# Rescheduling the attention layer's batch pipeline: softmax stages and tile lags moved earlier across four engines

A Trainium2 kernel in raw Bass, reviewed for correctness before it was run.

## The reference

~~~python
import numpy as np
import jax
import jax.numpy as jnp
def _softmax(x, axis=-1):
    return jax.nn.softmax(x, axis=axis)
def _gelu(x):
    return jax.nn.gelu(x, approximate=True)
def _silu(x):
    return jax.nn.silu(x)
def _sigmoid(x):
    return jax.nn.sigmoid(x)
def _layernorm(x, axis=-1, eps=1e-05):
    m = jnp.mean(x, axis=axis, keepdims=True)
    v = jnp.var(x, axis=axis, keepdims=True)
    return (x - m) / jnp.sqrt(v + eps)
def _scatter_add(tgt, idx, src, axis=0):
    return tgt.at[idx].add(src)
def _segment_sum(src, seg, n):
    return jax.ops.segment_sum(src, seg, n)
kernel_name = 'mk_gnn_preln_d2_gnn_r32_3b4506'
def setup_inputs(seed: int=0):
    np.random.seed(seed)
    _w = jnp.asarray
    def _rec_inputs():
        import jax
        import jax.numpy as jnp
        _gk = jax.random.key(seed)
        x = -0.0003713 + 1 * jax.random.normal(jax.random.fold_in(_gk, 1), (50000, 256), jnp.float32)
        src = jax.random.randint(jax.random.fold_in(_gk, 2), (50000,), 0, 50000, jnp.int32)
        dst = jax.random.randint(jax.random.fold_in(_gk, 3), (50000,), 0, 50000, jnp.int32)
        _o = jnp.argsort(dst, stable=True)
        src = src[_o]
        dst = dst[_o]
        edge_attr_64 = -9.77346e-05 + 0.999888 * jax.random.normal(jax.random.fold_in(_gk, 12), (50000, 64), jnp.float32)
        return (x, src, dst, edge_attr_64)
    x, src, dst, edge_attr_64 = _rec_inputs()
    def _L0_gnn_setup():
        import jax, jax.numpy as jnp
        import numpy as np
        N_NODES = 50000
        N_EDGES = 25000
        IN_FEATS = 256
        HIDDEN = 256
        def _sage_conv(x, src, dst, Wl, bl, Wr):
            msg = x[src]
            agg = jax.ops.segment_sum(msg, dst, num_segments=N_NODES)
            cnt = jax.ops.segment_sum(jnp.ones((src.shape[0],), dtype=x.dtype), dst, num_segments=N_NODES)
            mean = agg / jnp.maximum(cnt, 1.0)[:, None]
            return mean @ Wl.T + bl + x @ Wr.T
        key = jax.random.key(seed)
        ks = jax.random.split(key, 8)
        x = jax.random.normal(ks[0], (N_NODES, IN_FEATS), dtype=jnp.float32)
        edge_index = jax.random.randint(ks[1], (2, N_EDGES), 0, N_NODES, dtype=jnp.int32)
        s = 1.0 / np.sqrt(IN_FEATS)
        W1l = jax.random.uniform(ks[2], (HIDDEN, IN_FEATS), minval=-s, maxval=s, dtype=jnp.float32)
        b1 = jax.random.uniform(ks[3], (HIDDEN,), minval=-s, maxval=s, dtype=jnp.float32)
        W1r = jax.random.uniform(ks[4], (HIDDEN, IN_FEATS), minval=-s, maxval=s, dtype=jnp.float32)
        s2 = 1.0 / np.sqrt(HIDDEN)
        W2l = jax.random.uniform(ks[5], (HIDDEN, HIDDEN), minval=-s2, maxval=s2, dtype=jnp.float32)
        b2 = jax.random.uniform(ks[6], (HIDDEN,), minval=-s2, maxval=s2, dtype=jnp.float32)
        W2r = jax.random.uniform(ks[7], (HIDDEN, HIDDEN), minval=-s2, maxval=s2, dtype=jnp.float32)
        return {'x': x, 'edge_index': edge_index, 'W1l': W1l, 'b1': b1, 'W1r': W1r, 'W2l': W2l, 'b2': b2, 'W2r': W2r}
    _L0_gnn_all = _L0_gnn_setup()
    _L0_gnn_in = {k: v for k, v in _L0_gnn_all.items() if k in ('W1l', 'b1', 'W1r', 'W2l', 'b2', 'W2r')}
    del _L0_gnn_all
    def _L1_gnn_setup():
        import jax, jax.numpy as jnp
        import numpy as np
        ALPHA = 0.2
        key = jax.random.key(seed)
        ks = jax.random.split(key, 6)
        N, E, F_IN, F_OUT, E_DIM = (50000, 25000, 256, 256, 64)
        h = jax.random.normal(ks[0], (N, F_IN), dtype=jnp.float32)
        e_feat = jax.random.normal(ks[1], (E, E_DIM), dtype=jnp.float32)
        W = jax.random.normal(ks[2], (F_OUT, F_IN), dtype=jnp.float32) * (1.0 / np.sqrt(F_IN))
        A = jax.random.normal(ks[3], (1, 2 * F_OUT + E_DIM), dtype=jnp.float32) * 0.05
        src = jax.random.randint(ks[4], (E,), 0, N, dtype=jnp.int32)
        dst = jax.random.randint(ks[5], (E,), 0, N, dtype=jnp.int32)
        return {'h': h, 'e_feat': e_feat, 'W': W, 'A': A, 'src': src, 'dst': dst}
    _L1_gnn_all = _L1_gnn_setup()
    _L1_gnn_in = {k: v for k, v in _L1_gnn_all.items() if k in ('W', 'A')}
    del _L1_gnn_all
    return {'x': x, 'src': src, 'dst': dst, 'edge_attr_64': edge_attr_64, 'L0_gnn_W1l': _L0_gnn_in['W1l'], 'L0_gnn_b1': _L0_gnn_in['b1'], 'L0_gnn_W1r': _L0_gnn_in['W1r'], 'L0_gnn_W2l': _L0_gnn_in['W2l'], 'L0_gnn_b2': _L0_gnn_in['b2'], 'L0_gnn_W2r': _L0_gnn_in['W2r'], 'L1_gnn_W': _L1_gnn_in['W'], 'L1_gnn_A': _L1_gnn_in['A']}
def reference(x, src, dst, edge_attr_64, L0_gnn_W1l, L0_gnn_b1, L0_gnn_W1r, L0_gnn_W2l, L0_gnn_b2, L0_gnn_W2r, L1_gnn_W, L1_gnn_A):
    import jax
    import jax.numpy as jnp
    def _L0_gnn_ref(x, edge_index, W1l, b1, W1r, W2l, b2, W2r):
        import jax, jax.numpy as jnp
        import numpy as np
        N_NODES = 50000
        N_EDGES = 25000
        IN_FEATS = 256
        HIDDEN = 256
        def _sage_conv(x, src, dst, Wl, bl, Wr):
            msg = x[src]
            agg = jax.ops.segment_sum(msg, dst, num_segments=N_NODES)
            cnt = jax.ops.segment_sum(jnp.ones((src.shape[0],), dtype=x.dtype), dst, num_segments=N_NODES)
            mean = agg / jnp.maximum(cnt, 1.0)[:, None]
            return mean @ Wl.T + bl + x @ Wr.T
        src, dst = (edge_index[0], edge_index[1])
        h = jax.nn.relu(_sage_conv(x, src, dst, W1l, b1, W1r))
        out = _sage_conv(h, src, dst, W2l, b2, W2r)
        return out
    def _L1_gnn_ref(h, e_feat, W, A, src, dst):
        import jax, jax.numpy as jnp
        import numpy as np
        ALPHA = 0.2
        N = h.shape[0]
        F_OUT = W.shape[0]
        z = h @ W.T
        z_src = z[src]
        z_dst = z[dst]
        a_src, a_dst, a_e = (A[0, :F_OUT], A[0, F_OUT:2 * F_OUT], A[0, 2 * F_OUT:])
        logits = z_src @ a_src + z_dst @ a_dst + e_feat @ a_e
        e = jax.nn.leaky_relu(logits, ALPHA)
        m = jax.ops.segment_max(e, dst, num_segments=N)
        ex = jnp.exp(e - m[dst])
        denom = jax.ops.segment_sum(ex, dst, num_segments=N)
        alpha = ex / denom[dst]
        h_out = jax.ops.segment_sum(alpha[:, None] * z_src, dst, num_segments=N)
        return h_out
    edge_index = jnp.stack([src, dst])
    h = jnp.maximum(_layernorm(x, axis=-1), 0.0)
    x = x + _L0_gnn_ref(h, edge_index, L0_gnn_W1l, L0_gnn_b1, L0_gnn_W1r, L0_gnn_W2l, L0_gnn_b2, L0_gnn_W2r)
    h = jnp.maximum(_layernorm(x, axis=-1), 0.0)
    x = x + _L1_gnn_ref(h, edge_attr_64, L1_gnn_W, L1_gnn_A, src, dst)
    return x
_drawn_inputs = setup_inputs
def setup_inputs(seed=0):
    import zlib
    import numpy as np
    out = dict(_drawn_inputs(seed))
    spreads = {}
    factors = {'L0_gnn_b1': 3.333}
    for name, (base, spread) in spreads.items():
        noise = np.random.default_rng([zlib.crc32(name.encode()), seed]).standard_normal(out[name].shape)
        drawn = base * np.exp(spread * noise) if base else spread * noise
        out[name] = jnp.asarray(drawn.astype(out[name].dtype))
    for name, factor in factors.items():
        out[name] = (out[name] * factor).astype(out[name].dtype)
    return out
~~~

## The kernel before

This version passed the check below.

Parts that the change does not touch are left out, as marked.

~~~python
from contextlib import ExitStack
import numpy as np
import concourse.bass as bass
from concourse import mybir
F32 = mybir.dt.float32
F32R = mybir.dt.float32r
BF16 = mybir.dt.bfloat16
I32 = mybir.dt.int32
ALU = mybir.AluOpType
ACT = mybir.ActivationFunctionType
AX_X = mybir.AxisListType.X
P = 128
QT = 4
U = 2
BT = U * QT
NB = 4
SLOTS = 5
PAIRS = [(b + h, b) for b in range(QT) for h in range(2)]
WIN = SLOTS * P
CH = 16
KCH = WIN // CH
FRONT = P
LN_G = 5
PAD_DST = 52000
SKIP = 1.0e6
BIG = 1.0e30
EPS = 1e-5
ALPHA = 0.2
LQ = 17
# ... lines 30 to 61 left out
def gnn_program(nc, x, src, dst, edge_attr, W1l, b1, W1r, W2l, b2, W2r, W, A, out):
    N, D = x.shape
    E = src.shape[0]
    ED = edge_attr.shape[1]
    H = D // P
    NT = (N + P - 1) // P
    TAIL = N - (NT - 1) * P
    NP = NT * P
    EC = (E + P - 1) // P
    ETAIL = E - (EC - 1) * P
    EB = 4
    NG = (NT + QT - 1) // QT
    LAST = NG * QT * P
    WPAIR = 2 * P + 1
    NBAT = NG // U
    PADS = 1200
    SR = (FRONT + E + PADS) // CH
    FC = (E + PADS) // CH
    FB = (FC + 511) // 512
    LB = (NT - 1) // LN_G
# ... lines 82 to 85 left out
    with ctx:
        def sb(name, shape, dt=F32):
            return ctx.enter_context(nc.sbuf_tensor(name, shape, dt))
        def sem(name):
            return ctx.enter_context(nc.semaphore(name))
        def dram(name, shape, dt=F32):
            return nc.dram_tensor(name, shape, dt, kind="Internal")
# ... lines 93 to 228 left out
        psA = [ctx.enter_context(nc.psum_tensor(f"psA{j}", [P, 512], F32)) for j in range(2)]
        psB = [ctx.enter_context(nc.psum_tensor(f"psB{j}", [P, 512], F32)) for j in range(4)]
        psX = ctx.enter_context(nc.psum_tensor("psX", [P, 512], F32))
        psY = ctx.enter_context(nc.psum_tensor("psY", [P, 512], F32))
# ... lines 233 to 315 left out
        L = [Layer(k) for k in range(3)]
# ... lines 317 to 346 left out
        a_row = sem("a_row")
        a_chain = sem("a_chain")
        a_exp = sem("a_exp")
        a_cols = sem("a_cols")
# ... lines 351 to 369 left out
        GDV = 17
# ... lines 371 to 489 left out
        def layer_sync(sp, k):
# ... lines 491 to 515 left out
            def body(T):
# ... lines 517 to 520 left out
                Z = T.at(-4 - d)
# ... lines 522 to 621 left out
        def layer_scalar(act, k):
            y = L[k]
            d = int(k == 1)
            def split(T):
                G = T.at(QT)
# ... lines 627 to 678 left out
        def layer_vector(dve, k):
            y = L[k]
            def split(T):
                G = T.at(QT)
# ... lines 683 to 765 left out
        def ln_sync(sp):
# ... lines 767 to 773 left out
            def body(T):
                B = T.at(-1)
# ... lines 776 to 788 left out
        def ln_vector(dve):
# ... lines 790 to 794 left out
            def body(T):
                B = T.at(-1)
# ... lines 797 to 805 left out
                C, Z = T.at(-2), T.at(-3)
# ... lines 807 to 861 left out
        def ln_scalar(act):
# ... lines 863 to 868 left out
            def body(T):
                B, C, Z = T.at(-1), T.at(-2), T.at(-3)
                for a in range(LN_G):
                    if C.real and a < ln_rows(C)[0]:
                        n = C.t * LN_G + a
                        act.wait_ge(ln_tp, n + 1)
                        if a >= 2 or C.after(1):
                            act.wait_ge(ln_dense, n - 1)
                        par = (C.j * LN_G + a) % 2
                        nc.scalar.activation(T_hi[:, par, :], psT[par][:, 0:D], ACT.Copy).then_inc(ln_hi, 1)
                    if a == 0 and Z.real:
                        copy_z(Z, ln_rows(Z)[0] - 1)
                    if a and C.real and a < ln_rows(C)[0]:
                        copy_z(C, a - 1)
                    if a == 0 and B.real:
                        act.wait_ge(ln_scale, B.t + 1)
                        if B.after(2):
                            act.wait_ge(ln_tp, (B.t - 1) * LN_G)
                    for b in ((0, 1), (2, 3), (4,), (), ())[a]:
                        if B.real and b < ln_rows(B)[0]:
                            g, n = ln_rows(B)
                            nc.scalar.activation(ln_h[0:n, B.j, b, :], ln_x[0:n, B.j, b, :], ACT.Relu,
                                                 bias=ln_nm[0:n, B.j, b:b + 1], scale=ln_rs[0:n, B.j, b:b + 1])\
                                .then_inc(ln_done, 1)
                if T.real:
                    g, n = ln_rows(T)
                    act.wait_ge(ln_aggr, T.t + 1)
                    nc.scalar.activation(ln_sd[0:n, T.j, 0:g], ln_mv[0:n, T.j, 0:g, 1], ACT.Sqrt,
                                         bias=eps[0:n, 0:1]).then_inc(ln_std, 1)
            act.wait_ge(s_const, 1)
            drive(act, Step, LB + 1, 2, body, flush=3, peel=2)
        AR, AQ = 125, 10
        AN = E // AR // AQ
        ALINKS = ED.bit_length()
        assert AR * AQ * AN == E and AN % 2 == 0
        def attr_pool(pool):
            by_part = edge_attr.rearrange("(p c) d -> p c d", p=AR)
            def load(q, j):
                nc.gpsimd.dma_start(ea[0:AR, j, :, :], by_part[:, bass.ds(q * AQ, AQ), :]).then_inc(a_ea[j], 16)
            def step(i, j, q, more):
                pool.wait_ge(a_ea[j], 16 * (i + 1))
                nc.gpsimd.tensor_tensor(ea_p[0:AR, j, :, :], ea[0:AR, j, :, :],
                                        a_edge[0:AR, :].unsqueeze(1).to_broadcast([AR, AQ, ED]),
                                        ALU.mult).then_inc(a_dv, 1)
                n, w = 1, ED // 2
                while w:
                    pool.wait_ge(a_dv, ALINKS * q + n)
                    if w == 1:
                        pool.sem_inc(s_turn, 1)
                    to = ea_p[0:AR, j, :, 0:w] if w > 1 else attr_l[0:AR, bass.ds(q * AQ, AQ)].unsqueeze(2)
                    nc.gpsimd.tensor_tensor(to, ea_p[0:AR, j, :, 0:w], ea_p[0:AR, j, :, w:2 * w],
                                            ALU.add).then_inc(a_dv, 1)
                    n, w = n + 1, w // 2
                assert n == ALINKS
                if more:
                    load(q + 2, j)
            pool.wait_ge(s_w, 16 * 9)
            for j in range(2):
                load(j, j)
            with pool.Fori(0, AN // 2 - 1) as i:
                for j in range(2):
                    step(i, j, 2 * i + j, True)
            for j in range(2):
                step(AN // 2 - 1, j, AN - 2 + j, False)
            pool.drain().then_inc(a_dv, 1)
            pool.wait_ge(a_dv, ALINKS * AN + 1)
            lin = attr_tab[:, :].rearrange("r c -> (r c)")
            nc.gpsimd.dma_start(lin[FRONT:FRONT + E].rearrange("(p c) -> p c", p=AR), attr_l[0:AR, :])\
                .then_inc(a_st, 16)
            nc.gpsimd.dma_start(lin[0:FRONT].rearrange("(p c) -> p c", p=16), zeros[0:16, 0:FRONT // 16])\
                .then_inc(a_st, 16)
            nc.gpsimd.dma_start(lin[FRONT + E:SR * CH].rearrange("(p c) -> p c", p=16),
                                zeros[0:16, 0:PADS // 16]).then_inc(a_st, 16)
            pool.wait_ge(a_st, 48)
            windows_of(pool, attr_tab, attr_w, a_win)
        def windows_of(pool, tab, buf, s):
            last_chunk = pool.to_reg(SR - 1)
            for c in range(KCH):
                nc.gpsimd.indirect_dma_start(
                    out=buf[:, c * CH:(c + 1) * CH], out_offset=None, in_=tab[:, :],
                    in_offset=bass.IndirectOffsetOnAxis(ap=chunk[:, c:c + 1], axis=0),
                    bounds_check=last_chunk, oob_is_err=False).then_inc(s, 16)
        LN = EC // LQ
        LDV = 3
        def rows_of_edges(sp, lin, buf, s):
            full = (EC - 1) // P * P
            sp.dma_start(buf[:, 0:full // P, :],
                         lin[0:full * P].rearrange("(b p c) -> p b c", p=P, c=P)).then_inc(s, 16)
            sp.dma_start(buf[0:EC - 1 - full, full // P, :],
                         lin[full * P:(EC - 1) * P].rearrange("(p c) -> p c", c=P)).then_inc(s, 16)
            sp.dma_start(buf[EC - 1 - full:EC - full, full // P, 0:ETAIL],
                         lin[(EC - 1) * P:E].unsqueeze(0)).then_inc(s, 16)
        def logits_pool(pool):
            last_row = pool.to_reg(EB * P * P - 1)
            def step(i, j, q, reuse):
                if reuse:
                    pool.wait_ge(l_dv, LDV * (q - 1))
                    pool.sem_inc(s_turn, 1)
                nc.gpsimd.tensor_copy(idx_l[:, j, 0, :], src_c[:, bass.ds(q * LQ, LQ)])
                nc.gpsimd.tensor_copy(idx_l[:, j, 1, :], dst_c[:, bass.ds(q * LQ, LQ)]).then_inc(l_idx, 1)
                pool.wait_ge(l_idx, q + 1)
                pool.sem_inc(s_turn, 1)
                for a, tab in enumerate((score_src, score_dst)):
                    for c in range(LQ):
                        nc.gpsimd.indirect_dma_start(
                            out=got_l[:, j, a, c:c + 1], out_offset=None, in_=tab[:, :],
                            in_offset=bass.IndirectOffsetOnAxis(ap=idx_l[:, j, a, c:c + 1], axis=0),
                            bounds_check=last_row, oob_is_err=False).then_inc(l_got[j], 16)
            step(0, 0, 0, False)
            step(0, 1, 1, False)
            with pool.Fori(1, LN // 2) as i:
                for j in range(2):
                    step(i, j, 2 * i + j, True)
            step(LN // 2, 0, LN - 1, True)
        def logits_vector(dve):
            def step(i, j, q):
                n = [0]
                def chain(ins):
                    n[0] += 1
                    ins.then_inc(l_dv, 1)
                    dve.wait_ge(l_dv, LDV * q + n[0])
                dve.wait_ge(l_got[j], 2 * LQ * 16 * (i + 1))
                chain(nc.vector.tensor_tensor(got_l[:, j, 0, :], got_l[:, j, 0, :], got_l[:, j, 1, :], ALU.add))
                chain(nc.vector.tensor_tensor(got_l[:, j, 0, :], got_l[:, j, 0, :],
                                              logit_c[:, bass.ds(q * LQ, LQ)], ALU.add))
                chain(nc.vector.scalar_tensor_tensor(logit_c[:, bass.ds(q * LQ, LQ)], got_l[:, j, 0, :], ALPHA,
                                                     got_l[:, j, 0, :], ALU.mult, ALU.max))
            dve.wait_ge(l_tp, 1)
            link(dve, nc.vector.tensor_copy(logit_c[:, :], psX[:, :]))
            with dve.Fori(0, LN // 2) as i:
                for j in range(2):
                    step(i, j, 2 * i + j)
            step(LN // 2, 0, LN - 1)
        psS = psZ
        CHAIN = 5
        def tile_of(B, j, lag):
            C, jj = (B, j - lag) if j >= lag else (B.at(-1), j - lag + BT)
            t = C.t * BT + jj
            return C, jj, t, C.real and not (isinstance(t, int) and t >= NT)
        def later(C, jj, n):
            return not isinstance(C.t, int) or C.t * BT + jj >= n
        def attention_sync(sp):
            y = L[2]
            def load_res(b, t, C, jj):
                if later(C, jj, 0):
                    sp.wait_ge(y.x, t - NB + 1)
                sp.dma_start(res[:, b, :], x1_tab[bass.ds(t * P, P), :]).then_inc(y.res_ld[b], 16)
            def body(B):
                N = B.at(1)
                if N.real:
                    if N.after(U):
                        sp.wait_ge(a_chain, (N.t - U + 1) * CHAIN)
                    sp.dma_start(sm_mask[:, N.j, :, :], pair_tab[bass.ds(N.t * BT, BT), :, :]).then_inc(a_mask[N.j], 16)
                for j in range(BT):
                    C, jj, t, real = tile_of(B, j, 4)
                    if real:
                        last = isinstance(t, int) and t == NT - 1
                        n = TAIL if last else P
                        sp.wait_ge(y.x, t + 1)
                        sp.dma_start(out[bass.ds(t * P, n), :], x_out[0:n, jj % NB, :]).then_inc(y.x_st[jj % NB], 16)
                        if not (isinstance(t, int) and t + NB >= NT):
                            load_res(jj % NB, t + NB, C, jj)
            for j in range(NB):
                sp.wait_ge(L[1].x_st[j], 16 * uses(NT, NB, j))
            sp.wait_ge(s_runs_st, 16 * 2 * QT)
            table_written(sp, 2)
            for b in range(NB):
                sp.dma_start(res[:, b, :], x1_tab[b * P:(b + 1) * P, :]).then_inc(y.res_ld[b], 16)
            drive(sp, Step, NBAT, U, body, lead=1, flush=1)
        def attention_pool(pool):
            y = L[2]
            last_row = pool.to_reg(NP - 1)
            def body(G):
                if G.after(U):
                    pool.wait_ge(y.rows_ld[G.j], 16 * U * SLOTS * G.i)
                    pool.sem_inc(s_turn, 1)
                nc.gpsimd.tensor_copy(idx_b[:, G.j, :, :],
                                      idx_c[:, :, bass.ds(G.t * U, U)].rearrange("p s g -> p g s")).then_inc(a_idx, 1)
                pool.wait_ge(a_idx, G.t + 1)
                for q in range(U):
                    for s in range(SLOTS):
                        if G.after(U):
                            pool.wait_ge(y.aggregated, (G.t - U) * BT + q * QT + min(s + 1, QT))
                        pool.sem_inc(s_turn, 1)
                        nc.gpsimd.indirect_dma_start(
                            out=ring[:, G.j, q * SLOTS + s, :], out_offset=None, in_=rows_tab[2][:, :],
                            in_offset=bass.IndirectOffsetOnAxis(ap=idx_b[:, G.j, q, s:s + 1], axis=0),
                            bounds_check=last_row, oob_is_err=False).then_inc(y.rows_ld[G.j], 16)
            drive(pool, Step, NBAT, U, body)
        def attention_tensor(pe):
            y = L[2]
            def aggregate(C, jj, t):
                pe.wait_ge(y.sel, t + 1)
                if later(C, jj, 2):
                    pe.wait_ge(y.x, t - 1)
                for h in range(2):
                    last = nc.tensor.matmul(psG[jj % 2][:, 0:D], sel_w[:, jj % NB, h, :],
                                            ring[:, C.j, jj // QT * SLOTS + jj % QT + h, 0:D],
                                            start=(h == 0), stop=(h == 1))
                last.then_inc(y.aggregated, 1)
            def body(B):
                N = B.at(1)
                for j in range(BT):
                    if j == 1 and B.real:
                        pe.wait_ge(a_chain, (B.t + 1) * CHAIN)
                        pe.sem_inc(s_turn_p, 1)
                        for n, buf in enumerate((sm_e, sm_b)):
                            for h in range(2):
                                last = nc.tensor.transpose(psY[:, (2 * n + h) * BT:(2 * n + h + 1) * BT],
                                                           buf[:, h * P:(h + 1) * P], ident[0:BT, 0:BT])
                        last.then_inc(a_cols, 1)
                    if j == 6 and N.real:
                        pe.wait_ge(a_sum, N.t + 1)
                        for h in range(2):
                            last = nc.tensor.transpose(psX[0:BT, h * P:(h + 1) * P], score_e[:, h, :], ident[:, :])
                        last.then_inc(a_row, 1)
                    C, jj, t, real = tile_of(B, j, 3)
                    if real:
                        aggregate(C, jj, t)
                    if j < 4 and N.real:
                        for n in (2 * j, 2 * j + 1):
                            pe.wait_ge(a_sel, N.t * BT + n + 1)
                            if later(N, n, 2):
                                pe.wait_ge(a_cp, N.t * BT + n - 1)
                            for h in range(2):
                                last = nc.tensor.transpose(psT_b[n % 2][:, h * P:(h + 1) * P], sel_1[:, N.j, n, h, :],
                                                           ident_b[:, :])
                            last.then_inc(a_tp, 1)
                    if 1 <= j < 5 and N.real:
                        for n in (2 * j - 2, 2 * j - 1):
                            pe.wait_ge(a_cp, N.t * BT + n + 1)
                            for h in range(2):
                                c = h * BT + n
                                last = nc.tensor.matmul(psS[N.j][:, 3 * c:3 * c + 3], sel_T[:, n % NB, h, :],
                                                        s_col[:, N.j, :, n], start=True, stop=True)
                            last.then_inc(a_dst, 1)
            pe.wait_ge(L[1].x, NT)
            drive(pe, Step, NBAT, U, body, lead=1, flush=1)
        def attention_scalar(act):
            y = L[2]
            def body(B):
                N = B.at(1)
                for j in range(BT):
                    if j == 0 and B.real:
                        act.wait_ge(a_chain, B.t * CHAIN + 3)
                        nc.scalar.activation(sm_e, sm_a, ACT.Exp).then_inc(a_exp, 1)
                    C, jj, t, real = tile_of(B, j, 2)
                    if real:
                        act.wait_ge(a_w, C.t + 1)
                        if later(C, jj, NB):
                            act.wait_ge(y.aggregated, t - NB + 1)
                        for h in range(2):
                            last = nc.scalar.activation(sel_w[:, jj % NB, h, :], sel_1[:, C.j, jj, h, :], ACT.Copy,
                                                        scale=w_c[:, C.j, h * BT + jj:h * BT + jj + 1])
                        last.then_inc(y.sel, 1)
                    if j < 4 and N.real:
                        for n in (2 * j, 2 * j + 1):
                            act.wait_ge(a_tp, N.t * BT + n + 1)
                            if later(N, n, NB):
                                act.wait_ge(a_dst, N.t * BT + n - NB + 1)
                            nc.scalar.activation(sel_T[:, n % NB, :, :].rearrange("p h e -> p (h e)"),
                                                 psT_b[n % 2], ACT.Copy).then_inc(a_cp, 1)
            drive(act, Step, NBAT, U, body, lead=1, flush=1)
        def attention_vector(dve):
            y = L[2]
            def add_residual(C, jj, t):
                b = jj % NB
                dve.wait_ge(y.aggregated, t + 1)
                dve.wait_ge(y.res_ld[b], 16 * (C.t * U + jj // NB + 1))
                if later(C, jj, NB):
                    dve.wait_ge(y.x_st[b], 16 * (C.t * U + jj // NB))
                nc.vector.tensor_tensor(x_out[:, b, :], psG[jj % 2][:, 0:D], res[:, b, :], ALU.add).then_inc(y.x, 1)
            def select(N, n):
                if N.after(U):
                    dve.wait_ge(y.sel, (N.t - U) * BT + n + 1)
                for h in range(2):
                    last = nc.vector.tensor_scalar(sel_1[:, N.j, n, h, :], iota_n[:, :],
                                                   loc_c[:, 2 * (n % QT) + h, bass.ds(N.t * U + n // QT, 1)],
                                                   None, ALU.is_equal)
                last.then_inc(a_sel, 1)
            def chain(N, n, ins):
                ins.then_inc(a_chain, 1)
                dve.wait_ge(a_chain, N.t * CHAIN + n)
            def softmax(N, j):
                rst = sm_mask[:, N.j, 1, :]
                if j == 5:
                    dve.wait_ge(y.rows_ld[N.j], 16 * U * SLOTS * (N.i + 1))
                    nc.vector.tensor_tensor(half_c[:, :, :], ring[:, N.j, :, D].rearrange("p (g s) -> p g s", g=U),
                                            attr_c[:, bass.ds(N.t * U, U), :], ALU.add).then_inc(a_half, 1)
                    dve.wait_ge(a_dst, (N.t + 1) * BT)
                    nc.vector.tensor_reduce(dst_e[:, :], psS[N.j][:, 0:6 * BT].rearrange("p (c a) -> p c a", a=3),
                                            AX_X, ALU.add).then_inc(a_half, 1)
                    dve.wait_ge(a_half, 3 * N.t + 2)
                    for h in range(2):
                        last = nc.vector.tensor_tensor(
                            sum_e[:, h, :].rearrange("p (g b) -> p g b", g=U), half_c[:, :, h:h + QT],
                            dst_e[:, h * BT:(h + 1) * BT].rearrange("p (g b) -> p g b", g=U), ALU.add)
                    last.then_inc(a_half, 1)
                    dve.wait_ge(a_half, 3 * N.t + 3)
                    nc.vector.scalar_tensor_tensor(score_e[:, :, :], sum_e[:, :, :], ALPHA, sum_e[:, :, :],
                                                   ALU.mult, ALU.max).then_inc(a_sum, 1)
                if j == 6:
                    dve.wait_ge(a_row, N.t + 1)
                    dve.wait_ge(a_mask[N.j], 16 * (N.i + 1))
                    chain(N, 1, nc.vector.tensor_tensor_scan(sm_a, rst[:, 0:2 * P], psX[0:BT, 0:2 * P], -BIG,
                                                             ALU.add, ALU.max))
                    chain(N, 2, nc.vector.tensor_tensor_scan(sm_b[:, ::-1], rst[:, 2 * P:0:-1], sm_a[:, ::-1], -BIG,
                                                             ALU.add, ALU.max))
                if j == 7:
                    chain(N, 3, nc.vector.tensor_tensor(sm_a, psX[0:BT, 0:2 * P], sm_b, ALU.subtract))
            def sums(B):
                same = sm_mask[:, B.j, 0, :]
                dve.wait_ge(a_exp, B.t + 1)
                chain(B, 4, nc.vector.tensor_tensor_scan(sm_a, same[:, 0:2 * P], sm_e, 0.0, ALU.mult, ALU.add))
                chain(B, 5, nc.vector.tensor_tensor_scan(sm_b[:, ::-1], same[:, 2 * P:0:-1], sm_a[:, ::-1], 0.0,
                                                         ALU.mult, ALU.max))
            def body(B):
                N = B.at(1)
                for j in range(BT):
                    C, jj, t, real = tile_of(B, j, 4)
                    if real:
                        add_residual(C, jj, t)
                    if j == 0 and B.real:
                        sums(B)
                    if j == 1 and B.real:
                        dve.wait_ge(a_cols, B.t + 1)
                        nc.vector.reciprocal(inv_c[:, :], psY[:, 2 * BT:4 * BT]).then_inc(a_inv, 1)
                        dve.wait_ge(a_inv, B.t + 1)
                        nc.vector.tensor_tensor(w_c[:, B.j, :], psY[:, 0:2 * BT], inv_c[:, :], ALU.mult)\
                            .then_inc(a_w, 1)
                    if N.real:
                        if j == 0:
                            nc.vector.tensor_scalar(s_col[:, N.j, :, :], score_p[:, :, bass.ds(N.t * BT, BT)], 0.0,
                                                    None, ALU.add)
                        if j < 4:
                            select(N, 2 * j)
                            select(N, 2 * j + 1)
                        softmax(N, j)
            dve.wait_ge(sc_kept, NT)
            parts_n = [0]
            def part(ins):
                link(dve, ins, s_parts, parts_n)
            part(nc.vector.tensor_copy(score_p[:, 0, :], score_c[:, 1, :]))
            part(nc.vector.tensor_tensor(rest[0], score_c[:, 1, :], score_p[:, 0, :], ALU.subtract))
            part(nc.vector.tensor_copy(score_p[:, 1, :], rest[0]))
            part(nc.vector.tensor_tensor(rest[1], rest[0], score_p[:, 1, :], ALU.subtract))
            part(nc.vector.tensor_copy(score_p[:, 2, :], rest[1]))
            dve.wait_ge(s_runs_st, 16 * 2 * QT)
            dve.wait_ge(L[1].aggregated, NT)
            table_written(dve, 2)
            for j in range(NB):
                dve.wait_ge(L[1].x_st[j], 16 * uses(NT, NB, j))
            drive(dve, Step, NBAT, U, body, lead=1, flush=1)
        def spread(dve, last_of_run, total):
            link(dve, nc.vector.tensor_tensor_scan(total[:, ::-1], next_w[:, ::-1], last_of_run[:, ::-1], 0.0,
                                                   ALU.mult, ALU.max))
        def to_columns(pe, parts):
            for bank, n, source in parts:
                last = nc.tensor.transpose(bank[:, n * NG:(n + 1) * NG], source, ident[0:NG, 0:NG])
            last.then_inc(s_tp, 1)
        TP_SRC, TP_DST, TP_W, TP_V, TP_FIRST, TP_IDX, TP_LOC, TP_WGT, TP_ATTR, TP_TALLY = range(1, 11)
        block = ctx.enter_context(nc.Block())
        @block.sync
        def _(sp):
            sp.wait_ge(s_const, 1)
            for tab, pad, fill, front in ((dst, dst_pad, pad_i, pad_f), (src, src_pad, pad_z, pad_z)):
                lin = pad[:, :].rearrange("r c -> (r c)")
                sp.dma_start(lin[FRONT:FRONT + E].rearrange("(a c) -> a c", a=16),
                             tab[0:E].rearrange("(a c) -> a c", a=16)).then_inc(s_pads, 16)
                sp.dma_start(lin[FRONT + E:SR * CH].rearrange("(a c) -> a c", a=16), fill[:, :]).then_inc(s_pads, 16)
                sp.dma_start(lin[0:FRONT].rearrange("(a c) -> a c", a=16), front[:, 0:FRONT // 16])\
                    .then_inc(s_pads, 16)
            for n, m in enumerate(mats):
                sp.dma_start(w_nat[:, n, :, :], m.rearrange("(h p) d -> p h d", p=P)).then_inc(s_w, 16)
            for n, b in enumerate((b1, b2)):
                sp.dma_start(bias_full[:, n, :], b.unsqueeze(0).to_broadcast([P, D])).then_inc(s_w, 16)
            sp.dma_start(a_col[:, :], A[0, 0:2 * D].rearrange("(q p) -> p q", p=P),
                         allow_slow_non_contiguous=True).then_inc(s_w, 16)
            sp.dma_start(a_edge[:, :], A[0:1, 2 * D:2 * D + ED].to_broadcast([P, ED])).then_inc(s_w, 16)
            sp.wait_ge(s_pads, 96)
            sp.dma_start(firsts_i[:, :], dst_pad[FRONT // CH:SR, 0:1].rearrange("r o -> o r"),
                         allow_slow_non_contiguous=True).then_inc(s_firsts, 16)
            for tab, buf in ((src, src_rows), (dst, dst_rows)):
                rows_of_edges(sp, tab, buf, s_edges)
            ln_sync(sp)
            sp.wait_ge(s_runs, 1)
            for b in range(QT):
                for a, w in enumerate((same_w, rst_w)):
                    sp.dma_start(pair_tab[:, a, :].rearrange("(g b) e -> b g e", b=QT)[b], w[:, b * P:b * P + WPAIR])\
                        .then_inc(s_runs_st, 16)
            general = is_general(sp)
            for k in range(3):
                with sp.If(general):
                    if k == 2:
                        sp.wait_ge(s_score_v, 2)
                        for a, tab in enumerate((score_src, score_dst)):
                            for b in range(EB):
                                sp.dma_start(tab[b * P * P:(b + 1) * P * P, :].rearrange("(r c) o -> r (c o)", c=P),
                                             score_r[:, a, b, :]).then_inc(s_score_st, 16)
                        sp.wait_ge(a_st, 48)
                        sp.wait_ge(l_attr, 1)
                        rows_of_edges(sp, attr_tab[:, :].rearrange("r c -> (r c)")[FRONT:FRONT + E], attr_r, l_rows)
                    general_sync(sp, k)
                    if k == 2:
                        layer_sync(sp, k)
                if k < 2:
                    layer_sync(sp, k)
                else:
                    with sp.Else():
                        attention_sync(sp)
            sp.wait_ge(s_runs_st, 16 * 2 * QT)
            for j in range(NB):
                sp.wait_ge(L[2].x_st[j], 16 * uses(NT, NB, j))
        @block.gpsimd
        def _(pool):
            pool_n = [0]
            def chain(ins):
                link(pool, ins, s_pl, pool_n)
            nc.gpsimd.memset(zeros[:, :], 0.0)
            nc.gpsimd.memset(eps[:, :], EPS)
            nc.gpsimd.memset(pad_i[:, :], PAD_DST)
            nc.gpsimd.memset(pad_f[:, :], -1)
            nc.gpsimd.memset(pad_z[:, :], 0)
            nc.gpsimd.memset(src_rows[:, :, :], 0)
            chain(nc.gpsimd.memset(dst_rows[:, :, :], PAD_DST))
            pool.sem_inc(s_const, 1)
            nc.gpsimd.memset(lower[:, :], 1.0)
            chain(nc.gpsimd.memset(ident[:, :], 0.0))
            nc.gpsimd.affine_select(out=ident[:, :], in_=ident[:, :], compare_op=ALU.not_equal, fill=1.0,
                                    base=0, pattern=[[-1, P]], channel_multiplier=1)
            chain(nc.gpsimd.drain())
            nc.gpsimd.tensor_copy(ident_b[:, :], ident[:, :])
            nc.gpsimd.affine_select(out=lower[:, :], in_=lower[:, :], compare_op=ALU.is_gt, fill=0.0,
                                    base=0, pattern=[[-1, P]], channel_multiplier=1)
            nc.gpsimd.memset(ones[:, :], 1.0)
            nc.gpsimd.memset(ones_b[:, :], 1.0)
            nc.gpsimd.iota(iota_i[:, :], pattern=[[1, P]], base=0, channel_multiplier=0)
            nc.gpsimd.iota(part_i[:, :], pattern=[[0, 1]], base=0, channel_multiplier=1)
            nc.gpsimd.iota(tile0_i[:, :], pattern=[[P, QT + 1]], base=0, channel_multiplier=QT * P)
            chain(nc.gpsimd.memset(bias_rows[:, :, :], 0.0))
            pool.sem_inc(s_const, 1)
            nc.gpsimd.memset(got_l[:, :, :, :], 0.0)
            nc.gpsimd.memset(arena[:, 8 * WIN:8 * WIN + 4 * P], 0.0)
            chain(nc.gpsimd.memset(score_c[:, :, :], 0.0))
            pool.wait_ge(s_chunk, 1)
            pool.wait_ge(s_pads, 96)
            windows_of(pool, dst_pad, dst_w, s_win)
            windows_of(pool, src_pad, src_w, s_win)
            attr_pool(pool)
            general = is_general(pool)
            for k in range(3):
                table_written(pool, k)
                with pool.If(general):
                    if k == 2:
                        pool.wait_ge(s_score_st, 32 * EB)
                        logits_pool(pool)
                    general_pool(pool, k)
                    layer_pool(pool, k, sums_tab[k])
                with pool.Else():
                    if k < 2:
                        layer_pool(pool, k, rows_tab[k])
                    else:
                        attention_pool(pool)
        @block.scalar
        def _(act):
            ln_scalar(act)
            general = is_general(act)
            for k in range(3):
                with act.If(general):
                    general_scalar(act, k)
                if k < 2:
                    layer_scalar(act, k)
                else:
                    with act.Else():
                        attention_scalar(act)
# ... lines 1344 to 1536 left out
_INS = ['x', 'src', 'dst', 'edge_attr_64', 'L0_gnn_W1l', 'L0_gnn_b1', 'L0_gnn_W1r', 'L0_gnn_W2l', 'L0_gnn_b2',
        'L0_gnn_W2r', 'L1_gnn_W', 'L1_gnn_A']
def kernel(**inputs):
# ... lines 1540 to 1543 left out
    for name in _INS:
        a = np.ascontiguousarray(inputs[name])
        arrays[f"in_{name}"] = a
        args.append(nc.dram_tensor(f"in_{name}", a.shape, mybir.dt.from_np(a.dtype), kind="ExternalInput").ap())
    shape = inputs['x'].shape
    args.append(nc.dram_tensor("out", tuple(shape), F32, kind="ExternalOutput").ap())
# ... lines 1550 to 1553 left out
~~~

## The change

The attention layer processes batches of eight tiles. While batch B is being weighted and aggregated, the scores of batch N = B+1 are prepared. The change finishes the whole softmax scan chain of N, the exponential and both sum scans included, inside the body of B, so that only the transpose to columns, the reciprocal and the multiply into `w_c` remain at step 0 of the next body. With the weights ready earlier, each engine takes its tiles one step sooner: lag 1 on ScalarE, 2 on TensorE, 3 on VectorE and the sync queue. The aim is shorter stalls at the batch boundary with the same arithmetic.

~~~diff
--- before.py
+++ after.py
@@ -1019,9 +1019,9 @@
                     if N.after(U):
                         sp.wait_ge(a_chain, (N.t - U + 1) * CHAIN)
                     sp.dma_start(sm_mask[:, N.j, :, :], pair_tab[bass.ds(N.t * BT, BT), :, :]).then_inc(a_mask[N.j], 16)
                 for j in range(BT):
-                    C, jj, t, real = tile_of(B, j, 4)
+                    C, jj, t, real = tile_of(B, j, 3)
                     if real:
                         last = isinstance(t, int) and t == NT - 1
                         n = TAIL if last else P
                         sp.wait_ge(y.x, t + 1)
@@ -1068,22 +1068,22 @@
                 last.then_inc(y.aggregated, 1)
             def body(B):
                 N = B.at(1)
                 for j in range(BT):
-                    if j == 1 and B.real:
+                    if j == 0 and B.real:
                         pe.wait_ge(a_chain, (B.t + 1) * CHAIN)
                         pe.sem_inc(s_turn_p, 1)
                         for n, buf in enumerate((sm_e, sm_b)):
                             for h in range(2):
                                 last = nc.tensor.transpose(psY[:, (2 * n + h) * BT:(2 * n + h + 1) * BT],
                                                            buf[:, h * P:(h + 1) * P], ident[0:BT, 0:BT])
                         last.then_inc(a_cols, 1)
-                    if j == 6 and N.real:
+                    if j == 5 and N.real:
                         pe.wait_ge(a_sum, N.t + 1)
                         for h in range(2):
                             last = nc.tensor.transpose(psX[0:BT, h * P:(h + 1) * P], score_e[:, h, :], ident[:, :])
                         last.then_inc(a_row, 1)
-                    C, jj, t, real = tile_of(B, j, 3)
+                    C, jj, t, real = tile_of(B, j, 2)
                     if real:
                         aggregate(C, jj, t)
                     if j < 4 and N.real:
                         for n in (2 * j, 2 * j + 1):
@@ -1108,12 +1108,12 @@
             y = L[2]
             def body(B):
                 N = B.at(1)
                 for j in range(BT):
-                    if j == 0 and B.real:
-                        act.wait_ge(a_chain, B.t * CHAIN + 3)
+                    if j == 6 and N.real:
+                        act.wait_ge(a_chain, N.t * CHAIN + 3)
                         nc.scalar.activation(sm_e, sm_a, ACT.Exp).then_inc(a_exp, 1)
-                    C, jj, t, real = tile_of(B, j, 2)
+                    C, jj, t, real = tile_of(B, j, 1)
                     if real:
                         act.wait_ge(a_w, C.t + 1)
                         if later(C, jj, NB):
                             act.wait_ge(y.aggregated, t - NB + 1)
@@ -1150,9 +1150,9 @@
                 ins.then_inc(a_chain, 1)
                 dve.wait_ge(a_chain, N.t * CHAIN + n)
             def softmax(N, j):
                 rst = sm_mask[:, N.j, 1, :]
-                if j == 5:
+                if j == 4:
                     dve.wait_ge(y.rows_ld[N.j], 16 * U * SLOTS * (N.i + 1))
                     nc.vector.tensor_tensor(half_c[:, :, :], ring[:, N.j, :, D].rearrange("p (g s) -> p g s", g=U),
                                             attr_c[:, bass.ds(N.t * U, U), :], ALU.add).then_inc(a_half, 1)
                     dve.wait_ge(a_dst, (N.t + 1) * BT)
@@ -1166,16 +1166,15 @@
                     last.then_inc(a_half, 1)
                     dve.wait_ge(a_half, 3 * N.t + 3)
                     nc.vector.scalar_tensor_tensor(score_e[:, :, :], sum_e[:, :, :], ALPHA, sum_e[:, :, :],
                                                    ALU.mult, ALU.max).then_inc(a_sum, 1)
-                if j == 6:
+                if j == 5:
                     dve.wait_ge(a_row, N.t + 1)
                     dve.wait_ge(a_mask[N.j], 16 * (N.i + 1))
                     chain(N, 1, nc.vector.tensor_tensor_scan(sm_a, rst[:, 0:2 * P], psX[0:BT, 0:2 * P], -BIG,
                                                              ALU.add, ALU.max))
                     chain(N, 2, nc.vector.tensor_tensor_scan(sm_b[:, ::-1], rst[:, 2 * P:0:-1], sm_a[:, ::-1], -BIG,
                                                              ALU.add, ALU.max))
-                if j == 7:
                     chain(N, 3, nc.vector.tensor_tensor(sm_a, psX[0:BT, 0:2 * P], sm_b, ALU.subtract))
             def sums(B):
                 same = sm_mask[:, B.j, 0, :]
                 dve.wait_ge(a_exp, B.t + 1)
@@ -1184,14 +1183,14 @@
                                                          ALU.mult, ALU.max))
             def body(B):
                 N = B.at(1)
                 for j in range(BT):
-                    C, jj, t, real = tile_of(B, j, 4)
+                    C, jj, t, real = tile_of(B, j, 3)
                     if real:
                         add_residual(C, jj, t)
+                    if j == 7 and N.real:
+                        sums(N)
                     if j == 0 and B.real:
-                        sums(B)
-                    if j == 1 and B.real:
                         dve.wait_ge(a_cols, B.t + 1)
                         nc.vector.reciprocal(inv_c[:, :], psY[:, 2 * BT:4 * BT]).then_inc(a_inv, 1)
                         dve.wait_ge(a_inv, B.t + 1)
                         nc.vector.tensor_tensor(w_c[:, B.j, :], psY[:, 0:2 * BT], inv_c[:, :], ALU.mult)\
~~~

## The check

The check is the build for the chip, then a run in the instruction-level simulator with its race detector on. The run must end, and the outputs must be finite and agree with the reference within bounds. The ways it can end:

A. it passes
B. a data race: two accesses to the same memory (SBUF, PSUM or DRAM) that nothing orders, a PSUM bank conflict among them
C. a semaphore race: a wait that different increments can meet, or an increment or clear that is not ordered with a wait and can change what the wait sees
D. deadlock or hang: instructions wait on each other for ever, whether the build finds the cycle, the simulator stops, or the run times out
E. NaN or inf turns up in an output or on the way
F. wrong values: finite, but they differ from the reference by more than the check allows
G. a read of memory that was never written or still holds another tile's data, or an access out of bounds
H. the build refuses the kernel: no space, an operand or instruction that the hardware rules do not allow, or a check of the builder such as low-precision accumulation
I. the chip stops the program with an error

## The review, before the run

Notation: step j of body B, with N = B+1. `tile_of` now uses lag 1 on ACT, 2 on PE, 3 on DVE and SP.

**Deadlock (highest risk).** The new chain for N:
- DVE j=4 waits `a_dst` at (N+1)·8. PE issues the last two of these at its j=4, after aggregating tile 2.
- That aggregate needs `y.sel` of tile 2 (ACT j=3) and `y.x` of tile 0 (DVE j=3). Both come earlier.
- PE j=5 waits `a_sum` (DVE j=4). DVE j=5 waits `a_row` (PE j=5) and runs chain steps 1 to 3.
- ACT j=6 waits `N.t * CHAIN + 3`, which DVE reached at j=5.
- DVE j=7 needs tile 4 aggregated (PE j=6, `y.sel` from ACT j=5), then `a_exp` (ACT j=6).
- PE j=0 of the next body waits `(B.t + 1) * CHAIN`, finished at DVE j=7. DVE j=0 waits tile 5 aggregated (PE j=7, ACT j=6), then `a_cols`.

No edge points forward.

At the boundary, ACT does tile 7 at j=0 and PE does tiles 6 and 7 at j=0 and 1. `select(N, n)` waits `y.sel` of batch B-1, whose tile 7 is done at ACT j=0. ACT j=1 needs `a_w` from DVE j=0.

Pool's last gather for N waits tile 7 of B-1 aggregated (PE j=1). DVE asks for `rows_ld` only at j=4. Mask N is issued at the top of SP's body, once `a_chain` reaches B·5, and is used at DVE j=5.

**Single buffers.**
- `sm_e`: exp of N+1 overwrites it at ACT j=6 of body N. PE read it at j=0 of body N. DVE waits `a_cols` at j=0 before chain steps 1 to 3 of N+1, and ACT waits on step 3, so the write is ordered.
- `sm_a`: the exp read precedes chain step 4 through `a_exp`. All other accesses are on DVE, each followed by a `chain` wait.
- `sm_b`: PE's read precedes chain step 2 of the next batch through `a_cols`.
- `score_e`: read by PE at j=5, rewritten at DVE j=4 of the next body after the `a_row` wait.

**Double and ring buffers.**
- `sm_mask[N.j]`: `sums(N)` now uses N's slot. The reload waits all five links of the batch two earlier.
- `w_c`: rewriting slot B.j at B+2 follows DVE's wait for tile 7 of B to be aggregated.
- `sel_w`, `sel_T`, `x_out`, `res` and `ring` keep tile-numbered waits that do not depend on lag.

**PSUM.** The PSUM page of the Trainium skill says two engines on one bank and quadrant collide even at disjoint columns, so whole banks matter.
- `psX`: DVE's last read is chain step 3. The next PE write waits for a later `a_sum`.
- `psY`: both DVE reads at j=0 precede the chain that PE waits on.
- `psG`: guarded by `y.x` at t-1.
- `psS[N.j]`: rewritten two batches later.

**Semaphore counts.** `a_chain` still rises five per batch from DVE alone, 245 in total. `a_exp`, `a_cols`, `a_row` and `a_w` rise once per batch, 49 in total. DMA semaphores see no new overlap: the next load on a slot still follows consumption of the previous one.

**Ends of the pipeline.** NT = 391 and NBAT = 49.
- Body -1 runs N=0 through `sums(0)`.
- Body 48 has no real N, so no exp or sums is emitted.
- Body 49 drains DVE tiles 5 and 6. Tile 391 is skipped because its number is an integer there.
- All lags are below eight, so `flush=1` suffices.
- SP handles t=388 in body 48. That body must be static because its N is not real, so `load_res` past the end is suppressed.

**Same-engine dependencies and numerics.** The VectorE page warns that back-to-back VectorE operations need a wait for read-after-write. Chain steps 1 to 5 and `a_inv` keep theirs. Operations, shapes and dtypes are identical, and no new memory is read.

Least trusted place: reuse of single-buffered `sm_e` across PE, ACT and DVE. It is protected only transitively, but the path closes. `drive` is not shown, though its contract is unchanged.

A 93%, B 2%, C 1%, D 2%, E 0.5%, F 0.5%, G 0.5%, H 0.3%, I 0.2%.
Forecast: A.

## The result

The version passed the check.

## Which parts matter

Each of these was run through the same check:

- the change without its part at lines 1023 to 1023 (from `C, jj, t, real = tile_of(B, j, 4)`) of the kernel before: passed the check
- the change without its part at lines 1072 to 1080 (from `if j == 1 and B.real:`) of the kernel before: deadlocked ("DeadlockException: Deadlock detected! / simulate(): machine quiescent with 17 timeline(s) still parked — deadlock: /   core 0 I-11729: parked on SemWait { wait: SyncWait { sync_type: semaphore, id: 242, ant_name: Some("a_cols"), wait_mode: sem_ge_imm, wait_value: Some(1), wait_reg: None }, receive_overhead_ns: 7 }")
- the change without its part at lines 1112 to 1154 (from `if j == 0 and B.real:`) of the kernel before: passed the check

## Why

The riskiest place is step 0 of a body, where VectorE and TensorE need something from each other.

In VectorE's code order, step j=0 does `add_residual`, then `dve.wait_ge(a_cols, B.t + 1)`, then the reciprocal and `w_c`, and only afterwards `select(N, 0)` and `select(N, 1)`. In TensorE's order, the changed step j=0 first waits `pe.wait_ge(a_chain, (B.t + 1) * CHAIN)`, transposes `sm_e` and `sm_b`, and increments `a_cols`. After that come the aggregate and `pe.wait_ge(a_sel, N.t * BT + n + 1)`. So `a_cols` is produced ahead of the wait that needs VectorE's selection. The five links it needs were completed by `sums(N)` at j=7 of the previous body.

The run without the part at lines 1072 to 1080 decides this. It puts the column transposes back at j=1 and the row transposes back at j=6, and it deadlocked on `a_cols` with `wait_value: Some(1)`. That value belongs to VectorE's wait in body 0.

- VectorE stands at `a_cols >= 1`, before its `select(N, 0)` for N=1.
- TensorE's j=0 then has no column transposes and no real tile to aggregate. It comes to the `a_sel` wait for 1·8 + 0 + 1 = 9, before its j=1 transposes.

VectorE waits for TensorE's j=1, and TensorE waits for VectorE's selection. The message as printed names only the `a_cols` wait; TensorE's place is read from the code.

The row transposes are probably not the cause. VectorE's wait on `a_row` for N=0 lies in body -1, earlier in its code than the parked wait, so it had already passed. Moving that line back alone was not run.

**Exp and sums.** VectorE now waits for `a_exp` at j=7. ScalarE issues the exponential at j=6 after `N.t * CHAIN + 3`, which VectorE reaches at j=5. Putting back lines 1112 to 1154 together (exponential at the next body's j=0, ScalarE lag 2, score step at j=5) also passed. There VectorE waits at j=7 while ScalarE goes on to the next j=0, and nothing ScalarE does before the exponential needs `sums`. The change of index does matter by the code. Left as `sums(B)` at j=7, body -1 would end with three links, TensorE would wait for five in body 0, and VectorE would wait for `a_cols` (not run).

**Store lag.** With the sync queue left at lag 4 the check also passed. Stores wait on `y.x`, and `add_residual` waits on `y.x_st` by tile number, so one step of delay only uses up slack.

**Shared buffers.** TensorE's read of `sm_e` increments `a_cols`. VectorE waits for it before links 1 to 3 of the next batch, and ScalarE waits for link 3 before overwriting. The same `a_cols` wait protects `sm_b`, which link 2 rewrites. `psX` is rewritten only after a later `a_sum`, behind VectorE's last read. `psY` is rewritten only after the next batch's five links, behind both reads. Dropping the `a_cols` wait would leave VectorE's reads of `psY` unordered with the column transposes; `sm_e` and `sm_b` would then rest on TensorE's program order ahead of `a_row`, which link 1 waits for (not run).

**What is not settled.** The lags on TensorE and VectorE, and the merge of link 3 into j=5, were not taken out one by one. The third run reverted several pieces together and does not separate them. No timing is shown, so whether the change makes the kernel faster is open.

## On a chip

The pass does not show the chip's timing, so the gain and the real overlap of the engines remain open. The Trainium skill's PSUM page says that two engines on one bank and quadrant at once raise an error even at disjoint columns; the waits on `a_sum`, `a_row`, `a_chain` and `a_cols` in the code keep `psX` and `psY` apart. No chip run is shown.

## The review in hindsight

The forecast was right. What decided it was following the chain of engines through the steps and across the boundary, down to "PE j=0 of the next body waits `(B.t + 1) * CHAIN`, finished at DVE j=7", and closing `sm_e` through `a_cols`.

There is one real gap. "No edge points forward" was argued mostly with step numbers, yet both sides of `a_cols` lie in the same step, where the order inside the step decides. The review never weighed TensorE's `a_sel` wait at j=0, which stands after the column transposes, against VectorE's `select`, which now stands after the `a_cols` wait. That is the pair that deadlocked when the TensorE part was put back. The review gave its least trust to `sm_e` instead, a reuse whose ordering is the same as before the change.

## What to carry to other kernels

When a pipeline stage moves to an earlier step, recheck its producer and its consumer together. For handshakes within one step, compare the order of waits and increments inside that step on both engines, since equal step numbers prove nothing. Here, leaving one engine's transposes at their old steps deadlocked, while a later store, or an exponential and its neighbours put back together, still passed. Look first for a wait placed ahead of work that the other engine needs before it can signal.
